# A change to a kernel

A Trainium2 kernel in raw Bass. Each change is traced through the code before it is run; then its result is given, and at the end why.

## The inputs

From the reference program:

~~~python
kernel_name = 'mk_rec_standalone_d1_rec_r8_fbc810'
_drawn_inputs = setup_inputs
def setup_inputs(seed: int=0):
    np.random.seed(seed)
    _w = jnp.asarray
    def _rec_inputs():
        import jax
        import jax.numpy as jnp
        _rk = jax.random.key(seed)
        r_target_key = -0.00154741 + 1.00114 * jax.random.normal(jax.random.fold_in(_rk, 1), (512, 64), jnp.float32)
        r_item_keys = -0.00010897 + 0.999902 * jax.random.normal(jax.random.fold_in(_rk, 2), (512, 200, 64), jnp.float32)
        r_item_values = 0.000157846 + 1.00013 * jax.random.normal(jax.random.fold_in(_rk, 3), (512, 200, 64), jnp.float32)
        r_mask = jax.random.randint(jax.random.fold_in(_rk, 4), (512, 200), 0, 2, jnp.int32)
        return (r_target_key, r_item_keys, r_item_values, r_mask)
    r_target_key, r_item_keys, r_item_values, r_mask = _rec_inputs()
    def _L0_rec_setup():
        import jax, jax.numpy as jnp
        import numpy as np
        B, L, D = (512, 200, 64)
        key = jax.random.key(seed)
        ks = jax.random.split(key, 7)
        target_key = jax.random.normal(ks[0], (B, D), dtype=jnp.float32)
        item_keys = jax.random.normal(ks[1], (B, L, D), dtype=jnp.float32)
        item_values = jax.random.normal(ks[2], (B, L, D), dtype=jnp.float32)
        mask = jax.random.randint(ks[3], (B, L), 0, 2, dtype=jnp.int32)
        scale = 1.0 / np.sqrt(D)
        W_target = jax.random.uniform(ks[4], (D, D), jnp.float32, -scale, scale)
        W_item = jax.random.uniform(ks[5], (D, D), jnp.float32, -scale, scale)
        W_value = jax.random.uniform(ks[6], (D, D), jnp.float32, -scale, scale)
        return {'target_key': target_key, 'item_keys': item_keys, 'item_values': item_values, 'mask': mask, 'W_target': W_target, 'W_item': W_item, 'W_value': W_value}
    _L0_rec_all = _L0_rec_setup()
    _L0_rec_in = {k: v for k, v in _L0_rec_all.items() if k in ('W_target', 'W_item', 'W_value')}
    del _L0_rec_all
    return {'r_target_key': r_target_key, 'r_item_keys': r_item_keys, 'r_item_values': r_item_values, 'r_mask': r_mask, 'L0_rec_W_target': _L0_rec_in['W_target'], 'L0_rec_W_item': _L0_rec_in['W_item'], 'L0_rec_W_value': _L0_rec_in['W_value']}
def setup_inputs(seed=0):
    import zlib
    import numpy as np
    out = dict(_drawn_inputs(seed))
    spreads = {}
    factors = {}
    for name, (base, spread) in spreads.items():
        noise = np.random.default_rng([zlib.crc32(name.encode()), seed]).standard_normal(out[name].shape)
        drawn = base * np.exp(spread * noise) if base else spread * noise
        out[name] = jnp.asarray(drawn.astype(out[name].dtype))
    for name, factor in factors.items():
        out[name] = (out[name] * factor).astype(out[name].dtype)
    return out
~~~

## The kernel

This version passes the check below.

~~~python
from contextlib import ExitStack
import concourse.bass as bass
from concourse import mybir
ALU = mybir.AluOpType
ACT = mybir.ActivationFunctionType
F32 = mybir.dt.float32
AX_X = mybir.AxisListType.X
P = 128
GRP = 4
GU = P // GRP
NT = 2
QUADS = GU // 4
QUADS_T = QUADS // NT
OCT = 8
OCTS = GU // OCT
OCTS_T = OCTS // NT
PAIRS_T = GU // 2 // NT
HALVES_T = PAIRS_T // 2
FULL = 128
HALF = 64
EIGHTH = 8
REPS = P // EIGHTH
PITCH_Q = GU + 4
PITCH_O = GU + OCT
PITCH_OH = GU + 2 * OCT
PITCH_P = GU + 2
PITCH_PH = GU + 4
LATE = GU // NT
MASKED = 1.0e8
def masked_attention_kernel(nc, w_query, targets, w_value_cols, mask_rows, keys, values_a, values_b, out):
    B, D = out.shape
    L = mask_rows.shape[2]
    NBLK = B // P
    VB = 2 * D
    OB = OCT * D
    QB = 2 * L
    KCOLS = QUADS_T * GRP * QB
    assert FULL + HALF + EIGHTH == L and 2 * D == P and B % P == 0
    A_HALF = OB
    A_FULL = A_HALF + GRP * OB
    A_COLS = A_FULL + OCTS_T * GRP * OB
    B_FULL = GRP * OB
    B_COLS = B_FULL + OCTS_T * GRP * OB
    CUTS = (0, 5, 7, PAIRS_T)
    out_blocks = out.rearrange("(n u) d -> n u d", u=P)
    with ExitStack() as ctx:
        def sb(name, shape, dt=F32):
            return ctx.enter_context(nc.sbuf_tensor(name, shape, dt))
        def psum(name, shape):
            return ctx.enter_context(nc.psum_tensor(name, shape, F32))
        def sem(name):
            return ctx.enter_context(nc.semaphore(name))
        key_ring = sb("key_ring", [P, NT, KCOLS])
        value_a = sb("value_a", [P, A_COLS])
        value_b = sb("value_b", [P, B_COLS])
        w_query_sb = sb("w_query_sb", [D, 2, D])
        targets_sb = sb("targets_sb", [D, B])
        w_value_twice = sb("w_value_twice", [P, D])
        w_both = sb("w_both", [D, 2 * D])
        mask_sb = sb("mask_sb", [P, NBLK, L], mask_rows.dtype)
        mask_bias = sb("mask_bias", [P, NBLK, L])
        ident = sb("ident", [P, P])
        own_parity = sb("own_parity", [P, P // 2, 2])
        own_octet = sb("own_octet", [P, GRP, NT, OCTS_T, OCT])
        own_last = sb("own_last", [P, GRP, NT, OCTS_T, OCT])
        place_in_quad = sb("place_in_quad", [P, 4])
        in_pair = sb("in_pair", [P, 2])
        in_octet = sb("in_octet", [P, OCT])
        sta_query = sb("sta_query", [P, GRP, QUADS, PITCH_Q])
        sta_full = sb("sta_full", [P, GRP, OCTS, PITCH_O])
        sta_half = sb("sta_half", [P, GRP, NT, PITCH_OH])
        sta_eighth = sb("sta_eighth", [P, P])
        late_full = sb("late_full", [P, GRP, LATE + PAIRS_T * PITCH_P])
        late_half = sb("late_half", [P, GRP, LATE + HALVES_T * PITCH_PH])
        second_biased = sb("second_biased", [P, L])
        biased = sb("biased", [P, L])
        neg_max = sb("neg_max", [P, 1])
        expd = sb("expd", [P, L])
        half_twice = sb("half_twice", [P, 2, HALF])
        eighth_again = sb("eighth_again", [P, REPS, EIGHTH])
        exp_sum = sb("exp_sum", [P, NBLK])
        inv_sum = sb("inv_sum", [P, NBLK])
        context_slots = sb("context_slots", [P, OCT, D])
        context = sb("context", [P, D])
        context_late = sb("context_late", [P, 2, D])
        context_t = sb("context_t", [P, P])
        result = sb("result", [P, NBLK, D])
        ps_query = psum("ps_query", [P, B])
        ps_scores = psum("ps_scores", [P, 512])
        ps_turn_full = psum("ps_turn_full", [P, 512])
        ps_turn_rest = psum("ps_turn_rest", [P, 512])
        ps_context = psum("ps_context", [P, 512])
        ps_late = psum("ps_late", [P, 512])
        ps_small = psum("ps_small", [P, 512])
        ps_full_t = ps_turn_full[:, 0:P]
        ps_half_t = ps_turn_rest[:, 0:P]
        ps_eighth_t = ps_turn_rest[:, P:2 * P]
        ps_w_both = ps_small[0:D, 256:256 + 2 * D]
        ps_context_t = ps_small[:, 0:P]
        ps_project = ps_small[:, P:P + D]
        s_w_query = sem("s_w_query")
        s_targets = sem("s_targets")
        s_w_value = sem("s_w_value")
        s_mask = sem("s_mask")
        s_key = [sem(f"s_key{s}") for s in range(NT)]
        s_value = [sem(f"s_value{s}") for s in range(NT)]
        s_value_piece = [sem(f"s_value_piece{c}") for c in range(len(CUTS))]
        s_key_used = sem("s_key_used")
        s_value_used = sem("s_value_used")
        s_fill = sem("s_fill")
        s_ident = sem("s_ident")
        s_parity = sem("s_parity")
        s_own = sem("s_own")
        s_places = sem("s_places")
        s_query_zero = sem("s_query_zero")
        s_full_zero = sem("s_full_zero")
        s_half_zero = sem("s_half_zero")
        s_late_zero = sem("s_late_zero")
        s_both = sem("s_both")
        s_both_copied = sem("s_both_copied")
        s_query = sem("s_query")
        s_sta_even = sem("s_sta_even")
        s_sta_odd = sem("s_sta_odd")
        s_mask_bias = sem("s_mask_bias")
        s_second = sem("s_second")
        s_biased = sem("s_biased")
        s_neg_max = sem("s_neg_max")
        s_exp = sem("s_exp")
        s_half_twice = sem("s_half_twice")
        s_eighth_again = sem("s_eighth_again")
        s_inv_sum = sem("s_inv_sum")
        s_turn_full = sem("s_turn_full")
        s_turn_rest = sem("s_turn_rest")
        s_sta_full = sem("s_sta_full")
        s_sta_rest = sem("s_sta_rest")
        s_late_full = sem("s_late_full")
        s_late_half = sem("s_late_half")
        s_slots = sem("s_slots")
        s_context = sem("s_context")
        s_context_late = sem("s_context_late")
        s_context_t = sem("s_context_t")
        s_context_t_copied = sem("s_context_t_copied")
        s_project = sem("s_project")
        s_result = sem("s_result")
        s_stored = sem("s_stored")
        block = ctx.enter_context(nc.Block())
        @block.sync
        def _(sp):
            for n in range(NBLK):
                for s in range(NT):
                    if n > 0:
                        sp.wait_ge(s_key_used, NT * (n - 1) + s + 1)
                    sp.dma_start(key_ring[:, s, :], keys[n * NT + s]).then_inc(s_key[s], 16)
                if n > 0:
                    sp.wait_ge(s_value_used, NT * (n - 1) + 1)
                sp.dma_start(value_a[:], values_a[n]).then_inc(s_value[0], 16)
                if n > 0:
                    sp.wait_ge(s_value_used, NT * n)
                if n < NBLK - 1:
                    sp.dma_start(value_b[:], values_b[n]).then_inc(s_value[1], 16)
                else:
                    begin = 0
                    for c, cut in enumerate(CUTS):
                        end = B_FULL + cut * GRP * VB
                        sp.dma_start(value_b[:, begin:end], values_b[n][:, begin:end]).then_inc(s_value_piece[c], 16)
                        begin = end
        @block.gpsimd
        def _(pool):
            nc.gpsimd.memset(ident[:], 0.0).then_inc(s_fill, 1)
            pool.wait_ge(s_fill, 1)
            nc.gpsimd.affine_select(out=ident[:], in_=ident[:], compare_op=ALU.not_equal, fill=1.0, base=0,
                                    pattern=[[-1, P]], channel_multiplier=1).then_inc(s_ident, 1)
            nc.gpsimd.memset(sta_full[:], 0.0).then_inc(s_full_zero, 1)
            nc.gpsimd.memset(sta_half[:], 0.0).then_inc(s_half_zero, 1)
            nc.gpsimd.memset(own_octet[:], 1.0).then_inc(s_fill, 1)
            nc.gpsimd.memset(own_last[:], 1.0).then_inc(s_fill, 1)
            pool.wait_ge(s_fill, 3)
            def keep_rows(tile, columns, first_row, done):
                base, pattern = first_row
                nc.gpsimd.affine_select(out=columns, in_=columns, compare_op=ALU.is_ge, fill=0.0, base=-base,
                                        pattern=[[-step, count] for step, count in pattern],
                                        channel_multiplier=1).then_inc(s_fill, 1)
                pool.wait_ge(s_fill, done)
                nc.gpsimd.affine_select(out=columns, in_=columns, compare_op=ALU.is_ge, fill=0.0,
                                        base=base + EIGHTH - 1, pattern=[[step, count] for step, count in pattern],
                                        channel_multiplier=-1).then_inc(s_own, 1)
            octet_rows = [[OCTS_T * EIGHTH, GRP], [EIGHTH, OCTS_T], [0, OCT]]
            pair_rows = [[0, GRP], [EIGHTH, PAIRS_T], [0, 2]]
            late_pairs = own_last[:, :, 1].rearrange("p g o (i e) -> p g (o i) e", e=2)
            keep_rows(own_octet, own_octet[:, :, 0], (0, octet_rows), 4)
            keep_rows(own_octet, own_octet[:, :, 1], (HALF, octet_rows), 5)
            keep_rows(own_last, own_last[:, :, 0], (0, octet_rows), 6)
            keep_rows(own_last, late_pairs, (HALF, pair_rows), 7)
            nc.gpsimd.memset(late_full[:], 0.0).then_inc(s_late_zero, 1)
            nc.gpsimd.memset(late_half[:], 0.0).then_inc(s_late_zero, 1)
            for n in range(NBLK):
                pool.wait_ge(s_exp, n + 1)
                if n > 0:
                    pool.wait_ge(s_turn_rest, n)
                nc.gpsimd.tensor_copy(half_twice[:], expd[:, FULL:FULL + HALF].unsqueeze(1).to_broadcast([P, 2, HALF])) \
                    .then_inc(s_half_twice, 1)
        @block.scalar
        def _(act):
            act.dma_start(w_query_sb[:], w_query).then_inc(s_w_query, 16)
            act.dma_start(targets_sb[:], targets).then_inc(s_targets, 16)
            act.dma_start(mask_sb[:], mask_rows).then_inc(s_mask, 16)
            act.dma_start(w_value_twice[:], w_value_cols).then_inc(s_w_value, 16)
            act.wait_ge(s_both, 1)
            nc.scalar.mul(w_both[:], ps_w_both, float(D) ** -0.5).then_inc(s_both_copied, 1)
            def place_odd_queries(n):
                if n == 0:
                    act.wait_ge(s_query_zero, 1)
                    act.wait_ge(s_query, 1)
                else:
                    act.wait_ge(s_query, 2)
                    act.wait_ge(s_key_used, NT * n)
                users = ps_query[D:P, n * P:(n + 1) * P].rearrange("p (g i b e) -> p g i b e", g=GRP, b=2, e=2)
                nc.scalar.copy(sta_query[D:P, :, :, 1:4:2], users[:, :, :, :, 1]).then_inc(s_sta_odd, 1)
            def exponentials(n):
                act.wait_ge(s_neg_max, n + 1)
                if n > 0:
                    act.wait_ge(s_turn_full, n)
                    act.wait_ge(s_half_twice, n)
                    act.wait_ge(s_eighth_again, n)
                nc.scalar.activation(expd[:], biased[:], ACT.Exp, bias=neg_max[:, 0:1], scale=1.0,
                                     accum_out=exp_sum[:, n:n + 1]).then_inc(s_exp, 1)
            def place_full(n):
                if n == 0:
                    act.wait_ge(s_full_zero, 1)
                act.wait_ge(s_turn_full, n + 1)
                nc.scalar.copy(sta_full[:, :, :, 0:OCT], ps_full_t.rearrange("p (g o x) -> p g o x", g=GRP, x=OCT)) \
                    .then_inc(s_sta_full, 1)
            def place_late_full():
                act.wait_ge(s_late_zero, 2)
                nc.scalar.copy(
                    late_full[:, :, LATE:].rearrange("p g (i c) -> p g i c", c=PITCH_P)[:, :, :, 0:2],
                    ps_full_t.rearrange("p (g s i e) -> p g s i e", g=GRP, s=NT, e=2)[:, :, 1]).then_inc(s_late_full, 1)
            def copy_context_t(n):
                act.wait_ge(s_context_t, n + 1)
                if n > 0:
                    act.wait_ge(s_project, n)
                nc.scalar.copy(context_t[0:D, :], ps_context_t[0:D, :]).then_inc(s_context_t_copied, 1)
            def finish(n):
                act.wait_ge(s_project, n + 1)
                act.wait_ge(s_inv_sum, n + 1)
                nc.scalar.activation(result[:, n, :], ps_project, ACT.Copy, scale=inv_sum[:, n:n + 1]) \
                    .then_inc(s_result, 1)
                act.wait_ge(s_result, n + 1)
                act.dma_start(out_blocks[n], result[:, n, :]).then_inc(s_stored, 16)
            place_odd_queries(0)
            for n in range(NBLK):
                if n > 0:
                    copy_context_t(n - 1)
                    finish(n - 1)
                exponentials(n)
                place_full(n)
                if n < NBLK - 1:
                    place_odd_queries(n + 1)
            place_late_full()
            finish(NBLK - 1)
            act.wait_ge(s_stored, 16 * NBLK)
        @block.vector
        def _(dve):
            nc.vector.memset(sta_query[:], 0.0).then_inc(s_query_zero, 1)
            for e in range(2):
                nc.vector.memset(own_parity[e * D:(e + 1) * D, :, e], 1.0).then_inc(s_parity, 1)
                nc.vector.memset(own_parity[e * D:(e + 1) * D, :, 1 - e], 0.0).then_inc(s_parity, 1)
            dve.wait_ge(s_ident, 1)
            nc.vector.tensor_reduce(place_in_quad[:], ident[:].rearrange("p (q c) -> p c q", c=4), AX_X, ALU.add) \
                .then_inc(s_places, 1)
            nc.vector.tensor_reduce(in_octet[:], ident[:].rearrange("p (o x) -> p x o", x=OCT), AX_X, ALU.add) \
                .then_inc(s_places, 1)
            dve.wait_ge(s_places, 2)
            nc.vector.tensor_reduce(in_pair[:], place_in_quad[:].rearrange("p (b e) -> p b e", e=2), AX_X, ALU.add) \
                .then_inc(s_places, 1)
            def place_even_queries(n):
                if n == 0:
                    dve.wait_ge(s_query_zero, 1)
                    dve.wait_ge(s_query, 1)
                else:
                    dve.wait_ge(s_query, 2)
                    dve.wait_ge(s_key_used, NT * n)
                users = ps_query[0:D, n * P:(n + 1) * P].rearrange("p (g i b e) -> p g i b e", g=GRP, b=2, e=2)
                nc.vector.tensor_copy(sta_query[0:D, :, :, 0:4:2], users[:, :, :, :, 0]).then_inc(s_sta_even, 1)
            def shift(n):
                dve.wait_ge(s_key_used, NT * (n + 1))
                if n == 0:
                    dve.wait_ge(s_mask_bias, 1)
                    dve.wait_ge(s_places, 3)
                else:
                    dve.wait_ge(s_exp, n)
                nc.vector.scalar_tensor_tensor(second_biased[:], ps_scores[:, L:2 * L], in_pair[:, 1:2],
                                               mask_bias[:, n, :], ALU.mult, ALU.add).then_inc(s_second, 1)
                dve.wait_ge(s_second, n + 1)
                nc.vector.scalar_tensor_tensor(biased[:], ps_scores[:, 0:L], in_pair[:, 0:1],
                                               second_biased[:], ALU.mult, ALU.add).then_inc(s_biased, 1)
                dve.wait_ge(s_biased, n + 1)
                nc.vector.tensor_reduce(neg_max[:], biased[:], AX_X, ALU.max, negate=True).then_inc(s_neg_max, 1)
            def repeat_eighth(n):
                dve.wait_ge(s_exp, n + 1)
                if n > 0:
                    dve.wait_ge(s_turn_rest, n)
                nc.vector.tensor_copy(eighth_again[:],
                                      expd[:, FULL + HALF:L].unsqueeze(1).to_broadcast([P, REPS, EIGHTH])) \
                    .then_inc(s_eighth_again, 1)
            def place_rest(n):
                if n == 0:
                    dve.wait_ge(s_half_zero, 1)
                    dve.wait_ge(s_own, 4)
                dve.wait_ge(s_turn_rest, n + 1)
                halves = ps_half_t.rearrange("p (g s o x) -> p g s o x", g=GRP, s=NT, x=OCT)
                nc.vector.tensor_copy(sta_half[0:HALF, :, :, 0:OCT], halves[0:HALF, :, :, 0]).then_inc(s_sta_rest, 1)
                nc.vector.tensor_copy(sta_half[HALF:P, :, :, OCT:2 * OCT], halves[HALF:P, :, :, 1]) \
                    .then_inc(s_sta_rest, 1)
                own = own_octet if n < NBLK - 1 else own_last
                nc.vector.tensor_tensor(sta_eighth[:], ps_eighth_t, own[:].rearrange("p g s o x -> p (g s o x)"),
                                        ALU.mult).then_inc(s_sta_rest, 1)
            def place_late_half():
                dve.wait_ge(s_late_zero, 2)
                halves = ps_half_t.rearrange("p (g s h c) -> p g s h c", g=GRP, s=NT, c=4)
                late = late_half[:, :, LATE:].rearrange("p g (h c) -> p g h c", c=PITCH_PH)
                nc.vector.tensor_copy(late[0:HALF, :, :, 0:2], halves[0:HALF, :, 1, :, 0:2]).then_inc(s_late_half, 1)
                nc.vector.tensor_copy(late[HALF:P, :, :, 2:4], halves[HALF:P, :, 1, :, 2:4]).then_inc(s_late_half, 1)
            def invert_sum(n):
                dve.wait_ge(s_exp, n + 1)
                nc.vector.reciprocal(inv_sum[:, n:n + 1], exp_sum[:, n:n + 1]).then_inc(s_inv_sum, 1)
            def take_context(n):
                dve.wait_ge(s_value_used, NT * (n + 1) if n < NBLK - 1 else NT * n + 1)
                if n > 0:
                    dve.wait_ge(s_context, n)
                    dve.wait_ge(s_context_t, n)
                nc.vector.tensor_tensor(context_slots[:], ps_context[:].rearrange("p (x d) -> p x d", x=OCT),
                                        in_octet[:].unsqueeze(2).to_broadcast([P, OCT, D]), ALU.mult) \
                    .then_inc(s_slots, 1)
                dve.wait_ge(s_slots, n + 1)
                nc.vector.tensor_reduce(context[:], context_slots[:].rearrange("p x d -> p d x"), AX_X, ALU.add) \
                    .then_inc(s_context, 1)
            def add_late():
                dve.wait_ge(s_context, NBLK)
                dve.wait_ge(s_value_used, NT * NBLK)
                nc.vector.tensor_tensor(context_late[:], ps_late[:, 0:VB].rearrange("p (e d) -> p e d", e=2),
                                        context[:].unsqueeze(1).to_broadcast([P, 2, D]), ALU.add) \
                    .then_inc(s_context_late, 1)
            def keep_own_late():
                dve.wait_ge(s_parity, 4)
                dve.wait_ge(s_project, NBLK - 1)
                dve.wait_ge(s_context_t, NBLK)
                nc.vector.tensor_tensor(context_t[:], ps_context_t, own_parity[:].rearrange("p i e -> p (i e)"),
                                        ALU.mult).then_inc(s_context_t_copied, 1)
            place_even_queries(0)
            dve.wait_ge(s_mask, 16)
            nc.vector.tensor_scalar(mask_bias[:], mask_sb[:], -1.0, MASKED, ALU.add, ALU.mult).then_inc(s_mask_bias, 1)
            for n in range(NBLK):
                shift(n)
                repeat_eighth(n)
                place_rest(n)
                if n == NBLK - 1:
                    place_late_half()
                invert_sum(n)
                if n < NBLK - 1:
                    place_even_queries(n + 1)
                take_context(n)
            add_late()
            keep_own_late()
        @block.tensor
        def _(pe):
            pe.wait_ge(s_w_query, 16)
            nc.tensor.matmul(ps_w_both, w_query_sb[:, 0, :],
                             w_query_sb[:, 1, :].unsqueeze(1).to_broadcast([D, 2, D]),
                             start=True, stop=True).then_inc(s_both, 1)
            pe.wait_ge(s_both_copied, 1)
            pe.wait_ge(s_targets, 16)
            nc.tensor.matmul(ps_query[:, 0:P], w_both[:], targets_sb[:, 0:P], start=True, stop=True) \
                .then_inc(s_query, 1)
            def window(sta, g, i):
                return sta[:, g].rearrange("p i c -> p (i c)")[:, i * GU:(i + 1) * GU]
            def score(n, s):
                pe.wait_ge(s_key[s], 16 * (n + 1))
                if s == 0:
                    pe.wait_ge(s_sta_even, n + 1)
                    pe.wait_ge(s_sta_odd, n + 1)
                    if n > 0:
                        pe.wait_ge(s_biased, n)
                for k in range(QUADS_T):
                    for g in range(GRP):
                        c = (k * GRP + g) * QB
                        last = nc.tensor.matmul(
                            ps_scores[g * GU:(g + 1) * GU, 0:QB], window(sta_query, g, s * QUADS_T + k),
                            key_ring[:, s, c:c + QB], start=s == 0 and k == 0,
                            stop=s == NT - 1 and k == QUADS_T - 1)
                last.then_inc(s_key_used, 1)
            def turn_weights(n):
                if n == 0:
                    pe.wait_ge(s_ident, 1)
                pe.wait_ge(s_exp, n + 1)
                nc.tensor.transpose(ps_full_t, expd[:, 0:FULL], ident[:]).then_inc(s_turn_full, 1)
                if n > 0:
                    pe.wait_ge(s_sta_rest, 3 * n)
                pe.wait_ge(s_half_twice, n + 1)
                nc.tensor.transpose(ps_half_t, half_twice[:].rearrange("p r l -> p (r l)"), ident[:])
                pe.wait_ge(s_eighth_again, n + 1)
                nc.tensor.transpose(ps_eighth_t, eighth_again[:].rearrange("p r l -> p (r l)"), ident[:]) \
                    .then_inc(s_turn_rest, 1)
            def weigh_a(n):
                only = n == NBLK - 1
                pe.wait_ge(s_value[0], 16 * (n + 1))
                pe.wait_ge(s_sta_full, n + 1)
                if n > 0:
                    pe.wait_ge(s_slots, n)
                for k in range(OCTS_T):
                    for g in range(GRP):
                        c = A_FULL + (k * GRP + g) * OB
                        nc.tensor.matmul(ps_context[g * GU:(g + 1) * GU, :], window(sta_full, g, k),
                                         value_a[:, c:c + OB], start=k == 0, stop=False)
                pe.wait_ge(s_sta_rest, 3 * (n + 1))
                rows = HALF if only else P
                for g in range(GRP):
                    nc.tensor.matmul(ps_context[g * GU:(g + 1) * GU, :], sta_eighth[0:rows, g * GU:(g + 1) * GU],
                                     value_a[0:rows, 0:OB], start=False, stop=False)
                for g in range(GRP):
                    c = A_HALF + g * OB
                    last = nc.tensor.matmul(ps_context[g * GU:(g + 1) * GU, :], window(sta_half, g, 0),
                                            value_a[:, c:c + OB], start=False, stop=only)
                last.then_inc(s_value_used, 1)
            def weigh_b(n):
                pe.wait_ge(s_value[1], 16 * (n + 1))
                for g in range(GRP):
                    c = g * OB
                    nc.tensor.matmul(ps_context[g * GU:(g + 1) * GU, :], window(sta_half, g, 1),
                                     value_b[:, c:c + OB], start=False, stop=False)
                for k in range(OCTS_T):
                    for g in range(GRP):
                        c = B_FULL + (k * GRP + g) * OB
                        last = nc.tensor.matmul(ps_context[g * GU:(g + 1) * GU, :], window(sta_full, g, OCTS_T + k),
                                                value_b[:, c:c + OB], start=False, stop=k == OCTS_T - 1)
                last.then_inc(s_value_used, 1)
            def weigh_late():
                for g in range(GRP):
                    nc.tensor.matmul(ps_late[g * GU:(g + 1) * GU, 0:VB], sta_eighth[HALF:P, g * GU:(g + 1) * GU],
                                     value_a[HALF:P, g * VB:(g + 1) * VB], start=True, stop=False)
                pe.wait_ge(s_late_half, 2)
                pe.wait_ge(s_value_piece[0], 16)
                for h in range(HALVES_T):
                    for g in range(GRP):
                        c = (h * GRP + g) * VB
                        nc.tensor.matmul(ps_late[g * GU:(g + 1) * GU, 0:VB], late_half[:, g, h * GU:(h + 1) * GU],
                                         value_b[:, c:c + VB], start=False, stop=False)
                pe.wait_ge(s_late_full, 1)
                for k in range(PAIRS_T):
                    if k in CUTS:
                        pe.wait_ge(s_value_piece[CUTS.index(k) + 1], 16)
                    for g in range(GRP):
                        c = B_FULL + (k * GRP + g) * VB
                        last = nc.tensor.matmul(ps_late[g * GU:(g + 1) * GU, 0:VB], late_full[:, g, k * GU:(k + 1) * GU],
                                                value_b[:, c:c + VB], start=False, stop=k == PAIRS_T - 1)
                last.then_inc(s_value_used, 1)
            def turn_context(n):
                pe.wait_ge(s_context, n + 1)
                nc.tensor.transpose(ps_context_t[0:D, :], context[:], ident[:]).then_inc(s_context_t, 1)
            def turn_context_late():
                pe.wait_ge(s_context_late, 1)
                nc.tensor.transpose(ps_context_t, context_late[:].rearrange("p e d -> p (e d)"), ident[:]) \
                    .then_inc(s_context_t, 1)
            def project(n):
                if n == 0:
                    pe.wait_ge(s_w_value, 16)
                else:
                    pe.wait_ge(s_result, n)
                pe.wait_ge(s_context_t_copied, n + 1)
                rows = D if n < NBLK - 1 else P
                nc.tensor.matmul(ps_project, context_t[0:rows, :], w_value_twice[0:rows, :], start=True, stop=True) \
                    .then_inc(s_project, 1)
            for n in range(NBLK):
                for s in range(NT):
                    score(n, s)
                    if n == 0 and s == 0:
                        nc.tensor.matmul(ps_query[:, P:B], w_both[:], targets_sb[:, P:B], start=True, stop=True) \
                            .then_inc(s_query, 1)
                    if n > 0 and s == 0:
                        turn_context(n - 1)
                    if n > 0 and s == NT - 1:
                        project(n - 1)
                turn_weights(n)
                weigh_a(n)
                if n < NBLK - 1:
                    weigh_b(n)
            weigh_late()
            turn_context_late()
            project(NBLK - 1)
def kernel(**inputs):
    import numpy as np
    import concourse.bacc as bacc
    from concourse.bass_utils import run_bass_kernel_spmd
    target, mask = np.asarray(inputs["r_target_key"]), np.asarray(inputs["r_mask"])
    B, L = mask.shape
    D = target.shape[1]
    NBLK = B // P
    tiles = NBLK * NT
    k = np.asarray(inputs["r_item_keys"]).reshape(NBLK, GRP, NT, QUADS_T, 2, 2, L, D)
    k = k.transpose(0, 2, 5, 7, 3, 1, 4, 6).reshape(tiles, P, QUADS_T * GRP * 2 * L)
    v = np.asarray(inputs["r_item_values"]).reshape(NBLK, GRP, NT, OCTS_T, OCT, L, D)
    full = v[..., 0:FULL, :].transpose(0, 2, 5, 3, 1, 4, 6).reshape(NBLK, NT, FULL, OCTS_T * GRP * OCT * D)
    half = v[..., FULL:FULL + HALF, :].transpose(0, 2, 3, 5, 1, 4, 6).reshape(NBLK, NT, P, GRP * OCT * D)
    eighth = v[..., FULL + HALF:L, :].transpose(0, 2, 1, 3, 5, 4, 6).reshape(NBLK, NT, HALF, OCT * D)
    late = v[NBLK - 1, :, 1].reshape(GRP, PAIRS_T, 2, L, D)
    late_full = late[..., 0:FULL, :].transpose(3, 1, 0, 2, 4).reshape(FULL, PAIRS_T * GRP * 2 * D)
    late_half = late[..., FULL:FULL + HALF, :].reshape(GRP, HALVES_T, 2, 2, HALF, D)
    late_half = late_half.transpose(2, 4, 1, 0, 3, 5).reshape(P, HALVES_T * GRP * 2 * D)
    late_eighth = late[..., FULL + HALF:L, :].transpose(1, 3, 0, 2, 4).reshape(HALF, GRP * 2 * D)
    eighth = eighth.reshape(NBLK, P, OCT * D).copy()
    eighth[NBLK - 1, HALF:P] = late_eighth
    values_b = np.concatenate([half[:, 1], full[:, 1]], axis=2)
    values_b[NBLK - 1] = np.concatenate([late_half, late_full], axis=1)
    arrays = {
        "w_query": np.stack([inputs["L0_rec_W_target"], inputs["L0_rec_W_item"]], axis=1),
        "targets": target.T,
        "w_value_cols": np.concatenate([np.asarray(inputs["L0_rec_W_value"]).T] * 2, axis=0),
        "mask_rows": mask.reshape(NBLK, P, L).transpose(1, 0, 2),
        "keys": k,
        "values_a": np.concatenate([eighth, half[:, 0], full[:, 0]], axis=2),
        "values_b": values_b,
    }
    arrays = {name: np.ascontiguousarray(a) for name, a in arrays.items()}
    nc = bacc.Bacc("TRN2", target_bir_lowering=False, num_devices=1)
    args = [nc.dram_tensor(name, a.shape, mybir.dt.from_np(a.dtype), kind="ExternalInput").ap()
            for name, a in arrays.items()]
    out = nc.dram_tensor("out", target.shape, F32, kind="ExternalOutput").ap()
    masked_attention_kernel(nc, *args, out)
    r = run_bass_kernel_spmd(nc, [arrays], core_ids=[0])
    return r.results[0]["out"]
~~~

## The check

Each version is built for the chip and then run in the instruction-level simulator with its race detector on. The run must end, and the outputs must be finite and agree with the reference within bounds. A version can fail by a data race, a semaphore race, a deadlock, NaN or inf, wrong values, a read of memory that it has not written, or a refusal by the build. The simulator fills memory that was never written with NaN and refuses most reads of bytes that still belong to an earlier tile. The race detector takes semaphore waits and drains, with what follows from them, as order. Queue order serves between TensorE's matmuls and transposes, except in the row-tile case below; on another engine it does not order a compute instruction's write after an earlier compute instruction's read, whatever the distance. It also counts as data races, when nothing orders them, two engines on one PSUM bank and 32-partition quadrant, reads included; two matmuls from different row tiles of one tiling mode into one bank and quadrant; and two Pool instructions in which different Q7 cores both read or both write the same 16 partitions, the cores being counted from each operand's start partition. A wait on an engine's compute instruction covers its earlier compute instructions. Most reads of SBUF or PSUM bytes last written under another tensor's name are refused, padding included.

## Change 1, to the kernel above

~~~diff
--- before.py
+++ after.py
@@ -27,15 +27,22 @@
 PITCH_PH = GU + 4
 LATE = GU // NT
 MASKED = 1.0e8
-def masked_attention_kernel(nc, w_query, targets, w_value_cols, mask_rows, keys, values_a, values_b, out):
+def masked_attention_kernel(nc, first, keys, values_a, values_b, out):
     B, D = out.shape
-    L = mask_rows.shape[2]
+    L = FULL + HALF + EIGHTH
     NBLK = B // P
     VB = 2 * D
     OB = OCT * D
     QB = 2 * L
     KCOLS = QUADS_T * GRP * QB
-    assert FULL + HALF + EIGHTH == L and 2 * D == P and B % P == 0
+    W_TARGET = KCOLS
+    W_ITEM = W_TARGET + D
+    TARGETS = W_ITEM + D
+    W_VALUE = TARGETS + B // 2
+    MASK = W_VALUE + D
+    FIRST = MASK + NBLK * L
+    assert tuple(first.shape) == (P, FIRST)
+    assert 2 * D == P and B == 4 * P
     A_HALF = OB
     A_FULL = A_HALF + GRP * OB
     A_COLS = A_FULL + OCTS_T * GRP * OB
@@ -50,14 +57,17 @@
             return ctx.enter_context(nc.psum_tensor(name, shape, F32))
         def sem(name):
             return ctx.enter_context(nc.semaphore(name))
-        key_ring = sb("key_ring", [P, NT, KCOLS])
+        key_room = sb("key_room", [P, KCOLS + FIRST])
+        first_tile = key_room[:, KCOLS:]
+        key_slot = (key_room[:, KCOLS:2 * KCOLS], key_room[:, 0:KCOLS])
+        w_target = first_tile[:, W_TARGET:W_ITEM]
+        w_item = first_tile[:, W_ITEM:TARGETS]
+        targets = first_tile[:, TARGETS:W_VALUE]
+        w_value_twice = first_tile[:, W_VALUE:MASK]
+        mask = first_tile[:, MASK:FIRST].bitcast(mybir.dt.int32)
         value_a = sb("value_a", [P, A_COLS])
         value_b = sb("value_b", [P, B_COLS])
-        w_query_sb = sb("w_query_sb", [D, 2, D])
-        targets_sb = sb("targets_sb", [D, B])
-        w_value_twice = sb("w_value_twice", [P, D])
-        w_both = sb("w_both", [D, 2 * D])
-        mask_sb = sb("mask_sb", [P, NBLK, L], mask_rows.dtype)
+        w_both = sb("w_both", [P, 2 * D])
         mask_bias = sb("mask_bias", [P, NBLK, L])
         ident = sb("ident", [P, P])
         own_parity = sb("own_parity", [P, P // 2, 2])
@@ -85,7 +95,7 @@
         context_late = sb("context_late", [P, 2, D])
         context_t = sb("context_t", [P, P])
         result = sb("result", [P, NBLK, D])
-        ps_query = psum("ps_query", [P, B])
+        ps_query = [psum(f"ps_query{h}", [P, B // 2]) for h in range(2)]
         ps_scores = psum("ps_scores", [P, 512])
         ps_turn_full = psum("ps_turn_full", [P, 512])
         ps_turn_rest = psum("ps_turn_rest", [P, 512])
@@ -95,13 +105,9 @@
         ps_full_t = ps_turn_full[:, 0:P]
         ps_half_t = ps_turn_rest[:, 0:P]
         ps_eighth_t = ps_turn_rest[:, P:2 * P]
-        ps_w_both = ps_small[0:D, 256:256 + 2 * D]
+        ps_w_both = ps_small[:, 256:256 + 2 * D]
         ps_context_t = ps_small[:, 0:P]
         ps_project = ps_small[:, P:P + D]
-        s_w_query = sem("s_w_query")
-        s_targets = sem("s_targets")
-        s_w_value = sem("s_w_value")
-        s_mask = sem("s_mask")
         s_key = [sem(f"s_key{s}") for s in range(NT)]
         s_value = [sem(f"s_value{s}") for s in range(NT)]
         s_value_piece = [sem(f"s_value_piece{c}") for c in range(len(CUTS))]
@@ -150,7 +156,10 @@
                 for s in range(NT):
                     if n > 0:
                         sp.wait_ge(s_key_used, NT * (n - 1) + s + 1)
-                    sp.dma_start(key_ring[:, s, :], keys[n * NT + s]).then_inc(s_key[s], 16)
+                    if n == 0 and s == 0:
+                        sp.dma_start(first_tile, first).then_inc(s_key[s], 16)
+                    else:
+                        sp.dma_start(key_slot[s], keys[n * NT + s - 1]).then_inc(s_key[s], 16)
                 if n > 0:
                     sp.wait_ge(s_value_used, NT * (n - 1) + 1)
                 sp.dma_start(value_a[:], values_a[n]).then_inc(s_value[0], 16)
@@ -201,11 +210,7 @@
                     .then_inc(s_half_twice, 1)
         @block.scalar
         def _(act):
-            act.dma_start(w_query_sb[:], w_query).then_inc(s_w_query, 16)
-            act.dma_start(targets_sb[:], targets).then_inc(s_targets, 16)
-            act.dma_start(mask_sb[:], mask_rows).then_inc(s_mask, 16)
-            act.dma_start(w_value_twice[:], w_value_cols).then_inc(s_w_value, 16)
-            act.wait_ge(s_both, 1)
+            act.wait_ge(s_both, 2)
             nc.scalar.mul(w_both[:], ps_w_both, float(D) ** -0.5).then_inc(s_both_copied, 1)
             def place_odd_queries(n):
                 if n == 0:
@@ -214,7 +219,7 @@
                 else:
                     act.wait_ge(s_query, 2)
                     act.wait_ge(s_key_used, NT * n)
-                users = ps_query[D:P, n * P:(n + 1) * P].rearrange("p (g i b e) -> p g i b e", g=GRP, b=2, e=2)
+                users = ps_query[n // 2][D:P, n % 2 * P:(n % 2 + 1) * P].rearrange("p (g i b e) -> p g i b e", g=GRP, b=2, e=2)
                 nc.scalar.copy(sta_query[D:P, :, :, 1:4:2], users[:, :, :, :, 1]).then_inc(s_sta_odd, 1)
             def exponentials(n):
                 act.wait_ge(s_neg_max, n + 1)
@@ -280,7 +285,7 @@
                 else:
                     dve.wait_ge(s_query, 2)
                     dve.wait_ge(s_key_used, NT * n)
-                users = ps_query[0:D, n * P:(n + 1) * P].rearrange("p (g i b e) -> p g i b e", g=GRP, b=2, e=2)
+                users = ps_query[n // 2][0:D, n % 2 * P:(n % 2 + 1) * P].rearrange("p (g i b e) -> p g i b e", g=GRP, b=2, e=2)
                 nc.vector.tensor_copy(sta_query[0:D, :, :, 0:4:2], users[:, :, :, :, 0]).then_inc(s_sta_even, 1)
             def shift(n):
                 dve.wait_ge(s_key_used, NT * (n + 1))
@@ -348,8 +353,8 @@
                 nc.vector.tensor_tensor(context_t[:], ps_context_t, own_parity[:].rearrange("p i e -> p (i e)"),
                                         ALU.mult).then_inc(s_context_t_copied, 1)
             place_even_queries(0)
-            dve.wait_ge(s_mask, 16)
-            nc.vector.tensor_scalar(mask_bias[:], mask_sb[:], -1.0, MASKED, ALU.add, ALU.mult).then_inc(s_mask_bias, 1)
+            dve.wait_ge(s_key[0], 16)
+            nc.vector.tensor_scalar(mask_bias[:].rearrange("p n l -> p (n l)"), mask, -1.0, MASKED, ALU.add, ALU.mult).then_inc(s_mask_bias, 1)
             for n in range(NBLK):
                 shift(n)
                 repeat_eighth(n)
@@ -364,14 +369,19 @@
             keep_own_late()
         @block.tensor
         def _(pe):
-            pe.wait_ge(s_w_query, 16)
-            nc.tensor.matmul(ps_w_both, w_query_sb[:, 0, :],
-                             w_query_sb[:, 1, :].unsqueeze(1).to_broadcast([D, 2, D]),
-                             start=True, stop=True).then_inc(s_both, 1)
+            pe.wait_ge(s_key[0], 16)
+            for h in range(2):
+                rows = slice(h * D, (h + 1) * D)
+                nc.tensor.matmul(ps_w_both[rows, :], w_target[rows, :],
+                                 w_item[rows, :].unsqueeze(1).to_broadcast([D, 2, D]),
+                                 start=True, stop=True).then_inc(s_both, 1)
             pe.wait_ge(s_both_copied, 1)
-            pe.wait_ge(s_targets, 16)
-            nc.tensor.matmul(ps_query[:, 0:P], w_both[:], targets_sb[:, 0:P], start=True, stop=True) \
+            nc.tensor.matmul(ps_query[0][:, 0:P], w_both[0:D, :], targets[0:D, 0:P], start=True, stop=True) \
                 .then_inc(s_query, 1)
+            def other_queries():
+                nc.tensor.matmul(ps_query[0][:, P:2 * P], w_both[0:D, :], targets[0:D, P:2 * P], start=True, stop=True)
+                nc.tensor.matmul(ps_query[1][:, :], w_both[D:P, :], targets[D:P, :], start=True, stop=True) \
+                    .then_inc(s_query, 1)
             def window(sta, g, i):
                 return sta[:, g].rearrange("p i c -> p (i c)")[:, i * GU:(i + 1) * GU]
             def score(n, s):
@@ -386,7 +396,7 @@
                         c = (k * GRP + g) * QB
                         last = nc.tensor.matmul(
                             ps_scores[g * GU:(g + 1) * GU, 0:QB], window(sta_query, g, s * QUADS_T + k),
-                            key_ring[:, s, c:c + QB], start=s == 0 and k == 0,
+                            key_slot[s][:, c:c + QB], start=s == 0 and k == 0,
                             stop=s == NT - 1 and k == QUADS_T - 1)
                 last.then_inc(s_key_used, 1)
             def turn_weights(n):
@@ -462,9 +472,7 @@
                 nc.tensor.transpose(ps_context_t, context_late[:].rearrange("p e d -> p (e d)"), ident[:]) \
                     .then_inc(s_context_t, 1)
             def project(n):
-                if n == 0:
-                    pe.wait_ge(s_w_value, 16)
-                else:
+                if n > 0:
                     pe.wait_ge(s_result, n)
                 pe.wait_ge(s_context_t_copied, n + 1)
                 rows = D if n < NBLK - 1 else P
@@ -474,8 +482,7 @@
                 for s in range(NT):
                     score(n, s)
                     if n == 0 and s == 0:
-                        nc.tensor.matmul(ps_query[:, P:B], w_both[:], targets_sb[:, P:B], start=True, stop=True) \
-                            .then_inc(s_query, 1)
+                        other_queries()
                     if n > 0 and s == 0:
                         turn_context(n - 1)
                     if n > 0 and s == NT - 1:
@@ -511,12 +518,15 @@
     eighth[NBLK - 1, HALF:P] = late_eighth
     values_b = np.concatenate([half[:, 1], full[:, 1]], axis=2)
     values_b[NBLK - 1] = np.concatenate([late_half, late_full], axis=1)
+    halves = np.split(np.asarray(target).T, 2, axis=1)
+    small = np.concatenate([
+        np.concatenate([inputs["L0_rec_W_target"], inputs["L0_rec_W_item"], half_targets,
+                        np.asarray(inputs["L0_rec_W_value"]).T], axis=1) for half_targets in halves], axis=0)
+    mask_rows = np.ascontiguousarray(mask.reshape(NBLK, P, L).transpose(1, 0, 2).reshape(P, NBLK * L))
+    small = np.concatenate([small, mask_rows.view(np.float32)], axis=1)
     arrays = {
-        "w_query": np.stack([inputs["L0_rec_W_target"], inputs["L0_rec_W_item"]], axis=1),
-        "targets": target.T,
-        "w_value_cols": np.concatenate([np.asarray(inputs["L0_rec_W_value"]).T] * 2, axis=0),
-        "mask_rows": mask.reshape(NBLK, P, L).transpose(1, 0, 2),
-        "keys": k,
+        "first": np.concatenate([k[0], small], axis=1),
+        "keys": k[1:],
         "values_a": np.concatenate([eighth, half[:, 0], full[:, 0]], axis=2),
         "values_b": values_b,
     }
~~~

### Trace

1. Hunks in diff order.
 - Signature and constants: one `first` tensor replaces four small inputs. `KCOLS`=6400, `W_TARGET`=6400, `W_ITEM`=6464, `TARGETS`=6528, `W_VALUE`=6784, `MASK`=6848, `FIRST`=7648.
 - SBUF: `key_room` [128, 14048] replaces `key_ring`. Weights, targets and mask become views, and `w_both` grows to 128 partitions.
 - PSUM: `ps_query` becomes two tensors of 256 columns, and `ps_w_both` covers 128 partitions.
 - Semaphores: `s_w_query`, `s_targets`, `s_w_value` and `s_mask` go.
 - Sync: the first load fills `first_tile`, and later loads use `key_slot[s]` and `keys[n * NT + s - 1]`.
 - Scalar: its four loads go, `s_both` is awaited at 2, and the query slice changes.
 - Vector: the query slice changes, and the mask is read after `s_key[0]`.
 - Tensor: two `ps_w_both` matmuls, `other_queries`, `key_slot`, and no `s_w_value` wait.
 - Host: packs `small`, `first` and `k[1:]`.

2. Layout. `first_tile` is `key_room[:, 6400:14048]`, 7648 columns, which equals `FIRST`. Its key part occupies columns 6400:12800, exactly `key_slot[0]`. `key_slot[1]` is 0:6400. The small part occupies 12800:14048, outside both slots, so no later key load overwrites weights or mask. SBUF grows by 4992 bytes per partition in `key_room` and drops 512+2048+256+3200=6016 bytes; `w_both` keeps its 512. Space shrinks by 1024 bytes.

3. Key indices. For n=0, s=1 the load takes `keys[0]`, the old k[1]. For n=1, s=0 it takes `keys[1]`, the old k[2], after `s_key_used` reaches 1. For n=3, s=1 it takes `keys[6]`, the old k[7] and last of seven. The slot-0 reload therefore follows all slot-0 reads of `score(0, 0)`. That reload is also far from the small columns still read by the Vector and Tensor engines.

4. Host packing. `np.split(target.T, 2, axis=1)` gives two [64, 256] arrays. Each row group is 64+64+256+64=448 columns, and stacking gives 128 rows. The mask adds 4*200=800, making 1248, and k[0] makes 7648. The mask is contiguous int32 viewed as float32, so the bits are preserved. A float32-to-float32 copy involves no cast, and bits 0 and 1 are finite patterns. On chip, `.bitcast(mybir.dt.int32)` restores integers for VectorE, whose fp32 arithmetic is exact for 0 and 1. The output view of `mask_bias` has the same 800 columns in n, l order. The values agree with the old bias.

5. Could the shared `s_key[0]` be met by different increments? The first load brings 16. The next load on it is issued only after `s_key_used` >= 1, which follows PE's own wait for `s_key[0]` >= 16. All 16 increments of the first load therefore precede any of the second. DVE's wait at 16 may see a larger value, but the mask has landed in either case. The Trainium skill warns that two loads in flight on one semaphore mix their counts; here they are never in flight together.

6. Waits that left. PE starts with `pe.wait_ge(s_key[0], 16)`, covering `w_target`, `w_item`, `targets` and `w_value_twice`. DVE's `dve.wait_ge(s_key[0], 16)` covers the mask. ACT reads none of the loaded columns. `copy_context_t` and `finish` lose nothing. No cycle appears: the first load waits for nothing, PE computes `ps_w_both`, ACT copies at `s_both`=2, PE forms the first queries, both placers run, and `score(0, 0)` follows.

7. The `ps_w_both` matmuls. h=0 reads partitions 0-63 and writes 0-63; h=1 reads 64-127 and writes 64-127. They are different row tiles in one PSUM bank. The Trainium skill's PSUM page quotes the vendor as forbidding different row tiles in one bank at once, while its measured collision is per bank and quadrant, and the check counts bank and quadrant. Quadrants 0-1 and 2-3 do not meet. Each has `start=True`, so each overwrites in its own quadrants. ACT reads all four only after both increments. The result W_target.T @ W_item, repeated twice across columns, stands in both row halves of `w_both`.

8. The query matmuls. The first writes `ps_query[0][:, 0:P]` from row tile 0. `other_queries` writes `ps_query[0][:, P:2 * P]` from row tile 0, then `ps_query[1]` from row tile 64 (`w_both[D:P, :]`, `targets[D:P, :]`). Both of the latter cover all four quadrants and run back to back with no wait. Do they share a bank? Under separate banks they are legal. If two 1 KiB tensors were packed into one 2 KiB bank, this would be exactly the counted row-tile race. The printed code gives them separate names. Bank-sized placement needs 2+6=8 banks, which exactly fits PSUM's eight. The placement rule of `nc.psum_tensor` is not printed; the other PSUM tensors are declared at full bank width, so the code does not settle it. This remains open risk.

9. Does `s_query`=2 cover the middle matmul, which carries no increment? It is earlier on the same queue, and the Trainium skill's TensorE page says matmuls complete in program order, also across tiles. Placement of block 1 reads `ps_query[0][:, 128:256]`, block 2 reads `ps_query[1][:, 0:128]`, and block 3 reads `[:, 128:256]`: users 256-383 and 384-511, matching the second half of `targets`. DVE takes partitions 0-63 and ACT 64-127, in different quadrants. PE's writes in `other_queries` follow `score(0, 0)`, whose waits on `s_sta_even` and `s_sta_odd` end both readers of block 0.

10. Operand legality. Operands of each half matmul start together at partition 0 or 64. Outputs are at most 256 fp32 columns, within one bank. `project` still uses 64 rows, and 128 in the last block, and W_value.T is present in both halves. Every new view has its bytes written under `key_room` by the first load before its first read.

11. Weighing. Indices, values, semaphore counts and lifetimes close. The riskiest access is the row-tile-64 write to `ps_query[1]` directly after the row-tile-0 write to `ps_query[0]`; `ps_query = [psum(f"ps_query{h}", [P, B // 2]) for h in range(2)]` closes it provided each tensor gets its own bank. If not, the first failure would be a data race. The forecast is a pass, with that placement as the main reservation.

Verdict before the run: it passes the check (chance of passing: 68 in 100).

### Result

The version passed the check. It also gave the right result on a Trainium2 chip.

## Why change 1 passed

A near version failed with a data race:

~~~text
PsumBankConflict: PSUM bank conflict (core 0): PE WRITE(ps_query) and the earlier PE WRITE(ps_query) both use PSUM bank 0, partitions 0-31, and nothing orders them: the earlier instruction is PE instruction #20 and engine PE is only synchronized with PE instructions through #3. PSUM collision: two Tensor Engine matmuls from different row tiles (stationary operands at SBUF partitions 0 and 64, tiling mode 64x128) write the same PSUM bank quadrant (partitions 0-127 and 0-127) without ordering. The PE array runs different row tiles of one tiling mode concurrently; on trn2 this is NRT error 1004 (PSUM_COLLISION) at 4 or more fp32 columns per matmul and silently wrong sums at 1-2 columns.
[cut]
~~~

From that version to this one (the hunks that bear on the fault; 3 others are left out):

~~~diff
--- before.py
+++ after.py
@@ -96,5 +96,5 @@
         context_t = sb("context_t", [P, P])
         result = sb("result", [P, NBLK, D])
-        ps_query = psum("ps_query", [P, B])
+        ps_query = [psum(f"ps_query{h}", [P, B // 2]) for h in range(2)]
         ps_scores = psum("ps_scores", [P, 512])
         ps_turn_full = psum("ps_turn_full", [P, 512])
@@ -377,9 +377,9 @@
                                  start=True, stop=True).then_inc(s_both, 1)
             pe.wait_ge(s_both_copied, 1)
-            nc.tensor.matmul(ps_query[:, 0:P], w_both[0:D, :], targets[0:D, 0:P], start=True, stop=True) \
+            nc.tensor.matmul(ps_query[0][:, 0:P], w_both[0:D, :], targets[0:D, 0:P], start=True, stop=True) \
                 .then_inc(s_query, 1)
             def other_queries():
-                nc.tensor.matmul(ps_query[:, P:B // 2], w_both[0:D, :], targets[0:D, P:B // 2], start=True, stop=True)
-                nc.tensor.matmul(ps_query[:, B // 2:B], w_both[D:P, :], targets[D:P, :], start=True, stop=True) \
+                nc.tensor.matmul(ps_query[0][:, P:2 * P], w_both[0:D, :], targets[0:D, P:2 * P], start=True, stop=True)
+                nc.tensor.matmul(ps_query[1][:, :], w_both[D:P, :], targets[D:P, :], start=True, stop=True) \
                     .then_inc(s_query, 1)
             def window(sta, g, i):
~~~

The likeliest place to break was the pair of matmuls in `other_queries`. One reads `w_both[0:D, :]` and starts at partition 0; the next reads `w_both[D:P, :]` and starts at partition 64. Both write all 128 partitions, with no wait between them.

The deciding rule is stated by the message and by the Trainium skill's PSUM page: TensorE writes from different row tiles of one tiling mode into one bank and quadrant collide. Queue order does not separate them.

The near version declared `ps_query = psum("ps_query", [P, B])`, which is 512 fp32 columns, or one 2 KiB bank. Its two `other_queries` matmuls wrote columns 128:256 and 256:512 of that bank. The message reports two PE writes of `ps_query` in bank 0, from stationary operands at partitions 0 and 64. Instruction #20 is likely the row-tile-0 matmul in `other_queries`, since the message does not name the source line.

The passing version declares `ps_query = [psum(f"ps_query{h}", [P, B // 2]) for h in range(2)]`. Row tile 0 writes only `ps_query[0]` and row tile 64 only `ps_query[1]`. The clean run shows that the two do not share a bank.

The `ps_w_both` pair also uses both row tiles in one bank, but `ps_w_both[rows, :]` puts their outputs in partitions 0-63 and 64-127, so no quadrant is shared.

The trace in hindsight. The forecast was right. Step 8 decided it: it found the exact pair and made safety depend on separate banks. That placement was a guess about `nc.psum_tensor`, whose code is not printed. The result settles it, and the recount of 2+6=8 banks holds. The quadrant argument of step 7 also stood, in the simulator and on the chip.

Step 10 is false in "Every new view has its bytes written under `key_room` by the first load". `key_slot[1]` is `key_room[:, 0:KCOLS]`, columns 0:6400, filled by the load of `keys[0]` and guarded by `pe.wait_ge(s_key[s], 16 * (n + 1))`.

Step 3 is false in "far from the small columns". The reload ends at column 12800, exactly where they begin; the ranges are disjoint with no gap.

To carry over. When a change moves a matmul's operands to another start partition, list the matmuls of the other row tile that can run beside it and check that no two of them write one PSUM bank and quadrant. Disjoint columns do not help.
